# A change to a kernel

A Trainium2 kernel in raw Bass. Each change is traced through the code before it is run; then its result is given, and at the end why.

## The inputs

The reference program's inputs, by name, type and shape:

~~~text
x: float32 [8, 256, 128]
ctx_1024: float32 [8, 512, 128]
mask_1x1xSxS2_ik0: int32 [1, 1, 256, 512]
mask_Bx1x1xS2_if1: int32 [8, 1, 1, 512]
L0_xattn_wq: float32 [128, 128]
L0_xattn_bq: float32 [128]
L0_xattn_wk: float32 [128, 128]
L0_xattn_bk: float32 [128]
L0_xattn_wv: float32 [128, 128]
L0_xattn_bv: float32 [128]
L0_xattn_wo: float32 [128, 128]
L0_xattn_bo: float32 [128]
L0_ffn_W_in: float32 [128, 512]
L0_ffn_b_in: float32 [512]
L0_ffn_W_out: float32 [512, 128]
L0_ffn_b_out: float32 [128]
L1_xattn_wq: float32 [128, 128]
L1_xattn_bq: float32 [128]
L1_xattn_wk: float32 [128, 128]
L1_xattn_bk: float32 [128]
L1_xattn_wv: float32 [128, 128]
L1_xattn_bv: float32 [128]
L1_xattn_wo: float32 [128, 128]
L1_xattn_bo: float32 [128]
L1_ffn_gate_w: float32 [128, 8]
L1_ffn_gate_b: float32 [8]
L1_ffn_w1: float32 [8, 128, 512]
L1_ffn_b1: float32 [8, 512]
L1_ffn_w2: float32 [8, 512, 128]
L1_ffn_b2: float32 [8, 128]
L1_ffn_ws1: float32 [128, 512]
L1_ffn_bs1: float32 [512]
L1_ffn_ws2: float32 [512, 128]
L1_ffn_bs2: float32 [128]
L2_xattn_Wq_w: float32 [128, 128]
L2_xattn_Wq_b: float32 [128]
L2_xattn_Wk_w: float32 [128, 128]
L2_xattn_Wk_b: float32 [128]
L2_xattn_Wv_w: float32 [128, 128]
L2_xattn_Wv_b: float32 [128]
L2_xattn_Wo_w: float32 [128, 128]
L2_xattn_Wo_b: float32 [128]
L2_ffn_ln1_scale: float32 [128]
L2_ffn_ln1_shift: float32 [128]
L2_ffn_wq: float32 [128, 128]
L2_ffn_wk: float32 [128, 128]
L2_ffn_wv: float32 [128, 128]
L2_ffn_wo: float32 [128, 128]
L2_ffn_bo: float32 [128]
L2_ffn_ln2_scale: float32 [128]
L2_ffn_ln2_shift: float32 [128]
L2_ffn_gate_w: float32 [128, 8]
L2_ffn_w1: float32 [8, 128, 256]
L2_ffn_w2: float32 [8, 128, 256]
L2_ffn_w3: float32 [8, 256, 128]
L3_xattn_Wv: float32 [8, 8]
L3_xattn_Wk: float32 [8, 8]
L3_xattn_Wq: float32 [8, 8]
L3_xattn_Wo: float32 [128, 128]
L3_xattn_bo: float32 [128]
L3_ffn_Wr: float32 [8, 128]
L3_ffn_br: float32 [8]
L3_ffn_W1: float32 [8, 512, 128]
L3_ffn_b1: float32 [8, 512]
L3_ffn_W2: float32 [8, 128, 512]
L3_ffn_b2: float32 [8, 128]
L3_ffn_ln_w: float32 [128]
L3_ffn_ln_b: float32 [128]
~~~

## The kernel

This version passes the check below. Parts that the changes do not touch are left out, as marked.

~~~python
from contextlib import ExitStack
import concourse.bass as bass
from concourse import mybir
F32 = mybir.dt.float32
F32R = mybir.dt.float32r
BF16 = mybir.dt.bfloat16
I32 = mybir.dt.int32
U32 = mybir.dt.uint32
ALU = mybir.AluOpType
ACT = mybir.ActivationFunctionType
AX = mybir.AxisListType
B, S, D, SK = 8, 256, 128, 512
H, DH = 16, 8
NT = B * S // 128
QT = S // 128
HG = 4
STRIP = 32
K_ROWS = (1, 1 + 2 * DH, 1 + DH)
Q_ROWS = (1, 1 + DH, 1 + 2 * DH)
MAX_ROW = 1 + 3 * DH
MASK_ROWS = (0, MAX_ROW + 3)
NG = H // HG
TB = 4
NBLK = NT // TB
E = 8
MASKED = -float(2 ** 100)
ROUND = 1.5 * 2 ** 23
A8, A16 = 127.0, 32767.0
# ... lines 29 to 40 left out
BIASED = ("A0", "A1", "A2")
PHASES = ["A0", "F0", "A1", "F1", "A2", "AS", "F2", "A3", "F3"]
def att_counts(ph):
    nkt = ATT[ph]["nk"] // 128
    stats = 2 if ph == "A2" else 1
    return dict(
# ... lines 47 to 51 left out
        rstd_done=stats, mask_conv=1 if ph == "A3" else 0,
# ... lines 53 to 76 left out
        for ph in PHASES:
# ... lines 78 to 82 left out
    def start(self, name, ph):
        return self.base[ph].get(name, 0)
    def at(self, name, ph, b, k=0):
        b = b.b if isinstance(b, Batch) else b
        return self.base[ph].get(name, 0) + b * self.per[ph][name] + (k + 1)
class Batch:
    def __init__(self, off):
        self.b, self.half, self.parity = off, off // 2, off % 2
    def __add__(self, n):
        return Batch(self.b + n)
class Links:
    def __init__(self, eng, sem):
        self.eng, self.sem, self.n = eng, sem, 0
    def __call__(self, ins):
        self.until(self.mark(ins))
    def mark(self, ins):
        self.n += 1
        ins.then_inc(self.sem, 1)
        return self.n
    def until(self, mark):
        self.eng.wait_ge(self.sem, mark)
# ... lines 104 to 106 left out
def build(nc, t, out):
    cnt = Counts()
    with ExitStack() as ctx:
        def sb(name, shape, dt=F32):
            return ctx.enter_context(nc.sbuf_tensor(name, shape, dt))
        def sem(name):
            return ctx.enter_context(nc.semaphore(name))
        sig = {n: sem(n) for n in cnt.names}
        x_tok = sb("x_tok", [128, NT, D])
# ... lines 116 to 121 left out
        q_lo = sb("q_lo", [128, S], F32R)
        kf = sb("kf", [128, SK])
        k_hi = sb("k_hi", [128, SK], F32R)
        k_lo = sb("k_lo", [128, SK], F32R)
# ... lines 126 to 128 left out
        vaug = [sb(f"vaug{p}", [128, 4, H, 32]) for p in range(2)]
        prob = sb("prob", [128, 2, HG, 4 * S])
# ... lines 131 to 137 left out
        junk = sb("junk", [128, 3, SK], BF16)
# ... lines 139 to 148 left out
        w_ffn = sb("w_ffn", [128, 9 * 1024])
# ... lines 150 to 156 left out
        ident = sb("ident", [128, 128])
        ident_b = sb("ident_b", [128, 128], BF16)
        ident_r = sb("ident_r", [128, 128], F32R)
        ones_row = sb("ones_row", [1, SK])
        fixed = sb("fixed", [1, 2, 128])
        iota_e = sb("iota_e", [128, E])
        w_att = {a: sb(f"w_{a}", [128, 4, 128]) for a in ("A0", "A1", "A3")}
# ... lines 164 to 182 left out
        w2 = sb("w2", [128, 2, TB])
        eq = sb("eq", [128, 2, TB, E])
        comb = sb("comb", [128, TB, E + 1])
        combT = kf[0:E + 1, :]
# ... lines 187 to 193 stand in the diff
        awo = sb("awo", [128, 2, 4])
        svec = sb("svec", [128, 8])
        boutb = sb("boutb", [128, D])
        ps_s = [ctx.enter_context(nc.psum_tensor(f"ps_s{i}", [128, 512], F32)) for i in range(3)]
        ps_t = [ctx.enter_context(nc.psum_tensor(f"ps_t{i}", [128, 512], F32)) for i in range(3)]
        ps_h = [*ps_t, ps_s[2]]
        ps_av = ctx.enter_context(nc.psum_tensor("ps_av", [128, 512], F32))
        ps_m = ctx.enter_context(nc.psum_tensor("ps_m", [128, 512], F32))
        scratch = {n: nc.dram_tensor(f"{n}_parts", (2, H * STRIP, w), F32).ap() for n, w in (("q", S), ("k", SK))}
        ctx_in = [sem(f"ctx_in{p}") for p in range(2)]
# ... lines 204 to 210 stand in the diff
        mask_in = sem("mask_in")
        loaded_first = sem("loaded_first")
        bv_widened = sem("bv_widened")
        bias_made = sem("bias_made")
        loaded = sem("loaded")
        bd_loaded = sem("bd_loaded")
        watt_in = {a: sem(f"watt_in_{a}") for a in ("A2", "AS")}
        w_in = {ph: sem(f"w_in_{ph}") for ph in ("F0", "F1", "F2", "F3")}
# ... lines 219 to 231 stand in the diff
            return 16 * 2 * (ATTS.index(ph) * (B // 2) + bt.half + 1)
        def saved(ph, bt):
            return 16 * 3 * (ATTS.index(ph) * (B // 2) + bt.half + 1)
        def context_in(ph, bt):
            n = sum(a != "AS" for a in ATTS[:ATTS.index(ph)])
            return 16 * (n * (B // 2) + bt.half + 1)
        def wait(eng, name, value):
            if not (isinstance(value, int) and value <= 0):
                eng.wait_ge(sig[name], value)
# ... lines 241 to 265 left out
        def later(bt, g, n):
            return bt + (g + n) // NG, (g + n) % NG
        def turns(ph):
            return (E + 1, 3) if ph == "F1" else (E, 2)
        def first_weights(ph, e):
            if ph == "F2":
                return w_ffn[:, 0:4096].rearrange("p (t e f) -> p t e f", t=2, e=E)[:, :, e, :]
            return w_ffn[:, 512 * e:512 * (e + 1)].rearrange("p (t f) -> p t f", t=2)
        def halves(buf):
            return buf.rearrange("p (t f) -> p t f", t=2)
        def kt_of(ph, k):
            if ATT[ph]["nk"] == SK:
                return k
            return k // 2 if k % 2 == 0 else None
# ... lines 280 to 300 stand in the diff
                for i, w in enumerate(("ln1_scale", "ln1_shift", "ln2_scale", "ln2_shift")):
                    sp.dma_start(ln_cols[:, i:i + 1], t[w].rearrange("(d o) -> d o", o=1)).then_inc(loaded, 16)
                for i, w in enumerate(("F1_gate", "F2_gate", "F3_gate")):
                    sp.dma_start(gate[:, i, :], t[w]).then_inc(loaded, 16)
                for i, w in enumerate(("F1_gate_b", "F3_gate_b")):
                    sp.dma_start(gate_bb[:, i, :], t[w].rearrange("(o e) -> o e", o=1).to_broadcast([128, E])).then_inc(loaded, 16)
                for i, w in enumerate(("ln_w", "ln_b")):
                    sp.dma_start(lnw[:, i, :], t[w].rearrange("(o e) -> o e", o=1).to_broadcast([128, D])).then_inc(loaded, 16)
                sp.dma_start(boutb[:, :], t["F0_b2"].rearrange("(o e) -> o e", o=1).to_broadcast([128, D])).then_inc(loaded, 16)
                sp.dma_start(mask_q[:, :, :].bitcast(I32), t["mask_q"].rearrange("(c p) k -> p c k", p=128)).then_inc(loaded, 16)
                sp.dma_start(mask_T_i, t["mask_T"].rearrange("(c p) q -> p c q", p=128)).then_inc(loaded, 16)
                for i, w in enumerate("qkv"):
                    for h in range(H):
                        sp.dma_start(w_att["A3"][DH * h:DH * h + DH, i, DH * h:DH * h + DH], t[f"A3_{w}"]).then_inc(bd_loaded, 16)
            def load_ffn(ph, part):
                done = w_in[ph]
                if ph == "F0":
                    sp.dma_start(w_ffn[:, 0:512], t["F0_w1"]).then_inc(done, 16)
                    sp.dma_start(w_ffn[:, 512:1024].rearrange("p (c d) -> p c d", c=4), t["F0_w2"].rearrange("(c p) d -> p c d", p=128)).then_inc(done, 16)
                    sp.dma_start(b1c[:, 0:4], t["F0_b1"]).then_inc(done, 16)
                    return
                if part == 0:
                    wait(sp, "y_ready", cnt.start("y_ready", ph))
                    wait(sp, "h_done", cnt.start("h_done", ph))
                own = range(2 * part, 2 * part + 2)
                if ph in ("F1", "F3"):
                    ne = 9 if ph == "F1" else 8
                    sp.dma_start(w_ffn[:, 1024 * part:1024 * (part + 1)].rearrange("p (e f) -> p e f", e=2),
                                 t[f"{ph}_w1"][2 * part:2 * part + 2].rearrange("e d f -> d e f")).then_inc(done, 16)
                    for e in own:
                        sp.dma_start(w_ffn[:, 512 * (ne + e):512 * (ne + e + 1)].rearrange("p (c d) -> p c d", c=4), t[f"{ph}_w2"][e].rearrange("(c p) d -> p c d", p=128)).then_inc(done, 16)
                    if part == 0:
                        sp.dma_start(b1c[:, 0:32], t[f"{ph}_b1"]).then_inc(done, 16)
                        sp.dma_start(b2r[0:E, :], t[f"{ph}_b2"]).then_inc(done, 16)
                if ph == "F1" and part == 3:
                    sp.dma_start(w_ffn[:, 4096:4608], t["F1_ws1"]).then_inc(done, 16)
                    sp.dma_start(w_ffn[:, 512 * 17:512 * 18].rearrange("p (c d) -> p c d", c=4), t["F1_ws2"].rearrange("(c p) d -> p c d", p=128)).then_inc(done, 16)
                    sp.dma_start(b1c[:, 32:36], t["F1_bs1"]).then_inc(done, 16)
                    sp.dma_start(b2r[E:E + 1, :], t["F1_bs2"].rearrange("(o d) -> o d", o=1)).then_inc(done, 16)
                if ph == "F2":
                    if part < 2:
                        w = ("F2_w1", "F2_w2")[part]
                        sp.dma_start(w_ffn[:, 2048 * part:2048 * (part + 1)].rearrange("p (e f) -> p e f", e=E), t[w].rearrange("e d f -> d e f")).then_inc(done, 16)
                    for e in own:
                        sp.dma_start(w_ffn[:, 4096 + 256 * e:4096 + 256 * (e + 1)].rearrange("p (c d) -> p c d", c=2), t["F2_w3"][e].rearrange("(c p) d -> p c d", p=128)).then_inc(done, 16)
            def load_context(ph, bt):
                if ph == "AS":
                    return
                p = bt.parity
                sp.dma_start(ctxT[:, p, :], t["ctxT"][bass.ds(bt.b, 1)].rearrange("o d k -> d (o k)")).then_inc(ctx_in[p], 16)
                if ph == "A3":
                    sp.dma_start(mrow_i[:, :], t["mask_k"][bass.ds(bt.b, 1)].to_broadcast([H, SK])).then_inc(mask_in, 16)
# ... lines 353 to 369 left out
            def save_mask(bt):
                p = bt.parity
                wait(sp, "mask_conv", cnt.at("mask_conv", "A3", bt))
                for r in MASK_ROWS:
                    sp.dma_start(scratch["k"][p].rearrange("(h r) w -> h r w", h=H)[:, r, :], mrow[:, p, :]).then_inc(mask_saved[p], 16)
            def load_strips(ph, bt):
# ... lines 376 to 380 left out
                for g in range(NG):
                    sp.dma_start(kst[p][:, g, 0:nk].bitcast(F32), scratch["k"][p][128 * g:128 * (g + 1), 0:nk]).then_inc(stacked[p][g], 16)
                    sp.dma_start(qst[p][:, g, :].bitcast(F32), scratch["q"][p][128 * g:128 * (g + 1), :]).then_inc(stacked[p][g], 16)
            def first_contexts(ph):
                load_context(ph, Batch(0))
                if ph == "A3":
                    wait(sp, "mask_conv", cnt.at("mask_conv", ph, 0))
                load_context(ph, Batch(1))
            def next_context(ph, bt):
                wait(sp, "v_ready", cnt.at("v_ready", ph, bt + -2))
# ... lines 391 to 411 stand in the diff
                    wait(sp, "st_ready", cnt.start("st_ready", ph))
                    save_k(ph, Batch(0))
                    save_q(ph, Batch(0))
                    load_strips(ph, Batch(0))
                    next_context(ph, Batch(2))
                    if ph == "A3":
                        save_mask(Batch(1))
                    save_k(ph, Batch(1))
                    save_q(ph, Batch(1))
                    load_strips(ph, Batch(1))
# ... lines 422 to 442 left out
            for blk in range(NBLK):
                sp.wait_ge(sig["x_new"], cnt.at("x_new", "F3", blk))
                sp.dma_start(out_tiles[:, bass.ds(blk * TB, TB), :], x_tok[:, bass.ds(blk * TB, TB), :]).then_inc(stored, 16)
            sp.wait_ge(stored, 16 * NBLK)
        @block.gpsimd
        def _(pool):
# ... lines 449 to 455 left out
            pool.memset(w_att["A3"][:, 0:3, :], 0.0).then_inc(rows_made, 1)
# ... lines 457 to 469 left out
            pool.memset(comb[:, :, E:E + 1], 1.0).then_inc(setup_pool, 1)
            def power(ph, b, k, first, n):
                pool.wait_ge(sig["var_done"], cnt.at("var_done", ph, b, k))
                pool.tensor_tensor(rstd[:, bass.ds(first, n)], veps[:, bass.ds(first, n)], neg_half[:, 0:n], ALU.pow)\
                    .then_inc(sig["rstd_done"], 1)
# ... lines 475 to 477 left out
            def prepare_masks(bt):
# ... lines 479 to 481 left out
                pool.tensor_scalar(mrow[:, bt.parity, :], mrow_i[:, :], 0.0, MASKED / 2, ALU.is_equal, ALU.mult).then_inc(sig["mask_conv"], 1)
            def saved_last(saves, ph, bt):
                if bt.b:
                    pool.wait_ge(saves[1 - bt.parity], saved(ph, bt + -1))
                elif ph != "A0":
                    pool.wait_ge(saves[1], saved(ATTS[ATTS.index(ph) - 1], Batch(B - 1)))
            def split_k(ph, bt):
# ... lines 489 to 493 left out
                pool.tensor_tensor(k_lo[:, 0:nk], kf[:, 0:nk], k_hi[:, 0:nk].bitcast(F32), ALU.subtract).then_inc(sig["k_lo_done"], 1)
            def split_q(ph, bt):
# ... lines 496 to 499 left out
                pool.tensor_tensor(q_lo[:, :], qf[:, :], q_hi[:, :].bitcast(F32), ALU.subtract).then_inc(sig["q_lo_done"], 1)
            def split_maxima(ph, bt, g):
                buf = g % 2
                neg, rest = (m[:, buf, :].rearrange("p (q j) -> p q j", q=QT) for m in (mx, mrest))
                part = [mpart[:, buf, :, MAX_ROW + c:MAX_ROW + c + STRIP * (HG - 1) + 1:STRIP] for c in range(3)]
                pool.wait_ge(sig["max_done"], cnt.at("max_done", ph, bt, 8 * g + 7))
                wait(pool, "mt_ready", cnt.at("mt_ready", ph, bt, g) - 2)
                link(pool.tensor_copy(part[0], neg))
                link(pool.tensor_tensor(rest, neg, part[0], ALU.subtract))
                link(pool.tensor_copy(part[1], rest))
# ... lines 510 to 516 stand in the diff
                    ins = pool.tensor_scalar(xn[:, q, :], src[:, n, :], means[:, n:n + 1], rstd[:, n:n + 1], ALU.subtract, ALU.mult)
                ins.then_inc(sig["xn_done"], 1)
            def normalise_inner(ph, bt):
                pool.wait_ge(sig["rstd_done"], cnt.at("rstd_done", ph, bt, 0))
                for q in range(QT):
                    n = bt.b * QT + q
                    ins = pool.tensor_scalar(y_tok[:, n, :], x_tok[:, n, :], means[:, n:n + 1], rstd[:, n:n + 1], ALU.subtract, ALU.mult)
                ins.then_inc(sig["inner_done"], 1)
            def add_bias(ph, bt):
                dst = (y_tok if ph == "AS" else x_tok)[:, bt.b * QT:(bt.b + 1) * QT, :]
                wait(pool, "bias_ready", cnt.at("bias_ready", ph, 0))
                wait(pool, "xn_done", cnt.at("xn_done", ph, bt))
                pool.tensor_tensor(dst, dst, bo_bc[:, ATTS.index(ph) % 2:ATTS.index(ph) % 2 + 1, :].to_broadcast([128, QT, D]), ALU.add)\
                    .then_inc(sig["bias_in"], 1)
            def attention(ph):
                b0, b1 = Batch(0), Batch(1)
                if ph != "AS":
                    if ph == "A3":
                        prepare_masks(b0)
                    normalise_batch(ph, b0)
# ... lines 537 to 542 stand in the diff
                        split_maxima(ph, b0, g)
                def result_power(bt):
                    power(ph, bt, 0, bt.b * QT, QT)
                    if ph in ("A0", "A2"):
                        normalise_inner(ph, bt)
                def body(bt, first, last):
                    nph, nbt = following(ph, bt, 2)
                    for g in range(NG):
# ... lines 551 to 580 left out
            def experts(ph):
                ne, turn = turns(ph)
                def low_weights(blk, e):
                    wh, wl = w_parts[e % turn]
                    pool.wait_ge(sig["wh_done"], cnt.at("wh_done", ph, blk, e))
                    pool.tensor_tensor(halves(wl), first_weights(ph, e), halves(wh.bitcast(F32)), ALU.subtract).then_inc(sig["wl_done"], 1)
                def low_tokens(blk):
                    pool.wait_ge(sig["fxt_read"], cnt.at("fxt_read", ph, blk))
                    pool.tensor_tensor(x_lo[:, :], xfT[:, :], x_hi[:, :].bitcast(F32), ALU.subtract).then_inc(sig["xl_done"], 1)
# ... lines 590 to 598 left out
                pool.wait_ge(w_in[ph], W_PARTS[ph] * 16)
                for e in range(turn):
                    low_weights(0, e)
                low_tokens(0)
# ... lines 603 to 614 stand in the diff
                elif ph == "F0":
                    for i in range(2):
                        pool.wait_ge(max_given, i + 1)
                        pool.partition_all_reduce(aall[:, i:i + 1], amx[:, i:i + 1], 128, bass.bass_isa.ReduceOp.absmax).then_inc(max_all, 1)
                    for blk in range(NBLK):
# ... lines 620 to 623 left out
        def _(act):
            def exponentials(ph, bt, g, n):
# ... lines 626 to 631 left out
                nc.scalar.activation(row[:, S * kt:S * kt + w], ps_t[TURN[unit(ph, g, n) % 8]][:, 0:w], ACT.Exp).then_inc(sig["exp_done"], 1)
            def misc(what, ph, bt):
                nk = ATT[ph]["nk"]
                if what == "XT":
# ... lines 636 to 638 left out
                    if ph == "AS":
                        nc.scalar.activation(xnT[:, :], ps_m[:, 0:S], ACT.Identity, bias=ln_cols[:, 1:2],
                                             scale=ln_cols[:, 0:1]).then_inc(sig["xt_read"], 1)
                    else:
                        nc.scalar.activation(xnT[:, :], ps_m[:, 0:S], ACT.Copy).then_inc(sig["xt_read"], 1)
                elif what == "Q":
                    wait(act, "q_ready", cnt.at("q_ready", ph, bt))
                    wait(act, "q_lo_done", cnt.at("q_lo_done", ph, bt) - 1)
                    nc.scalar.activation(qf[:, :], ps_m[:, 0:S], ACT.Identity, bias=b_att[ph][:, 0:1],
                                         scale=ATT[ph]["scale"]).then_inc(sig["q_read"], 1)
                elif what == "K":
                    wait(act, "k_ready", cnt.at("k_ready", ph, bt))
                    wait(act, "k_lo_done", cnt.at("k_lo_done", ph, bt) - 1)
# ... lines 652 to 657 stand in the diff
                elif what == "ONT":
                    wait(act, "ont_ready", cnt.at("ont_ready", ph, bt))
                    wait(act, "o_ready", cnt.at("o_ready", ph, bt) - 1)
                    nc.scalar.activation(o_nT[:, :], ps_m[:, 0:S], ACT.Copy).then_inc(sig["ont_read"], 1)
            def read_values(ph, bt, g):
# ... lines 663 to 665 left out
                nc.scalar.activation(avs[:, g, :], ps_av[:, 0:S], ACT.Copy).then_inc(sig["av_read"], 1)
            def maxima_T(ph, bt, g):
                wait(act, "mt_ready", cnt.at("mt_ready", ph, bt, g))
                nc.scalar.activation(qmx[:, g % 2, :], ps_m[:, 0:S], ACT.Copy).then_inc(sig["mt_read"], 1)
            def attention(ph):
                b0 = Batch(0)
                if ph != "AS":
                    if ph in BIASED:
                        wait(act, "bias_in", cnt.start("bias_in", ph))
# ... lines 675 to 680 stand in the diff
                    vph, vbt = following(ph, bt, 1)
                    table = slots(nph or ph)
                    for g in range(NG):
                        nxt = unit_after(ph, bt, last, g, 1)
# ... lines 685 to 717 left out
            def quantised_ffn():
# ... lines 719 to 722 left out
                def body(blk):
                    for c in range(4):
                        wait(act, "h_ready", cnt.at("h_ready", ph, blk, c))
                        nc.scalar.activation(hid[:, c, bass.ds(blk * 512, 512)], ps_h[c][:, :],
                                             ACT.Gelu, bias=b1c[:, c:c + 1], scale=svec[:, c:c + 1]).then_inc(sig["h_done"], 1)
                for blk in range(NBLK):
                    body(blk)
            def experts(ph):
                ne, turn = turns(ph)
                def high_weights(e):
                    nc.scalar.activation(halves(w_parts[e % turn][0]), first_weights(ph, e), ACT.Copy).then_inc(sig["wh_done"], 1)
# ... lines 734 to 752 left out
                act.wait_ge(w_in[ph], W_PARTS[ph] * 16)
# ... lines 754 to 759 left out
            act.wait_ge(loaded_first, 16 * N_FIRST)
            act.wait_ge(setup_pool, 1)
# ... lines 762 to 772 left out
        def _(pe):
# ... lines 774 to 789 left out
            def scores_T(ph, bt, g, n, c):
# ... lines 791 to 799 left out
                dst = bank[:, S * c:S * (c + 1) - seen(ph, kt)]
                mm = pe.matmul(dst, kst[p][strip, g, kt * 128:(kt + 1) * 128], qmx[strip, g % 2, seen(ph, kt):],
                               start=mask in (None, "keys") or mask == "causal" and c == 0, stop=mask in (None, "keys") or mask == "full" and c == 1)
                if mask == "causal" and c == 1:
                    mm = pe.matmul(bank[:, :].rearrange("p (c s) -> p c s", c=2)[:, :, 0:128], ident_b[:, :],
                                   caus_T[:, 0:1, 0:128].to_broadcast([128, 2, 128]), start=False, stop=True)
                if c == 1:
                    mm.then_inc(sig["st_ready"], 1)
            def full_mask(ph, bt, g, n):
                turn, kp = unit(ph, g, n) % 8, n // HG
                wait(pe, "exp_done", cnt.at("exp_done", ph, bt, unit(ph, g, n)) - BACK[turn])
                pe.matmul(ps_t[TURN[turn]][:, :].rearrange("p (c s) -> p c s", c=2), ident_b[:, :], mask_T[:, 2 * kp:2 * kp + 2, :],
                          start=True, stop=False)
# ... lines 813 to 818 stand in the diff
                wait(pe, "exp_done", cnt.at("exp_done", ph, bt, unit(ph, g, HG * (kt // 2) + HG - 1)))
                buf = g % 2
                for j in range(HG):
                    mm = pe.matmul(ps_av[32 * j:32 * j + 32, q0:S], vaug[p][:, kt, HG * g + j, :],
                                   prob[:, buf, j, S * kt:S * (kt + 1) - q0], start=(kt == 0), stop=(kt == nkt - 1))
                mm.then_inc(sig["av_ready"], 1)
            def maxima_T(ph, bt, g):
                take_misc("mt_read", cnt.at("mt_read", ph, bt, g))
                wait(pe, "msplit", cnt.at("msplit", ph, bt, g))
                pe.matmul(ps_m[:, 0:S], ident_r[:, :], qst[bt.parity][:, g, :], start=True, stop=False)
                for q in range(QT):
                    mm = pe.matmul(ps_m[:, 128 * q:128 * (q + 1)], mpart[:, g % 2, q, :], ident_b[:, :], start=False, stop=q == QT - 1)
                mm.then_inc(sig["mt_ready"], 1)
            def output_bias(ph):
                take_misc("bias_ready", cnt.at("bias_ready", ph, 0))
                mm = pe.matmul(ps_m[:, 0:D], ones_row[:, 0:128], bo_att[ph][:, :], start=True, stop=ph not in BIASED)
                if ph in BIASED:
                    pe.wait_ge(bv_widened, BIASED.index(ph) + 1)
                    mm = pe.matmul(ps_m[:, 0:D], bv_wide[:, :], w_att[ph][:, 3, :], start=False, stop=True)
                mm.then_inc(bias_made, 1)
            def misc(what, ph, bt):
                nk, p = ATT[ph]["nk"], bt.parity
                w = w_att[ph]
                if what == "XT":
                    take_misc("xt_read", cnt.at("xt_read", ph, bt))
                    wait(pe, "xn_done", cnt.at("xn_done", ph, bt))
                    for q in range(QT):
                        mm = pe.transpose(ps_m[:, 128 * q:128 * (q + 1)], xn[:, q, :], ident[:, :])
                    mm.then_inc(sig["xt_ready"], 1)
                elif what == "Q":
                    take_misc("q_read", cnt.at("q_read", ph, bt))
                    wait(pe, "xt_read", cnt.at("xt_read", ph, bt))
                    pe.matmul(ps_m[:, 0:S], w[:, 0, :], xnT[:, :], start=True, stop=True).then_inc(sig["q_ready"], 1)
# ... lines 852 to 859 left out
                elif what == "V":
                    take_misc("v_read", cnt.at("v_read", ph, bt))
                    for kt in range(nk // 128):
                        src = (xnT if ph == "AS" else ctxT[:, p, :])
                        mm = pe.matmul(ps_m[:, 128 * kt:128 * (kt + 1)], src[:, 128 * kt:128 * (kt + 1)], w[:, 2, :],
                                       start=True, stop=True)
                    mm.then_inc(sig["v_ready"], 1)
                elif what in ("AVT0", "AVT1"):
                    q = int(what[-1])
                    take_misc("on_done", cnt.at("on_done", ph, bt, q))
                    wait(pe, "av_read", cnt.at("av_read", ph, bt, NG - 1))
                    for g in range(NG):
                        mm = pe.transpose(ps_m[:, 128 * g:128 * (g + 1)], avs[:, g, 128 * q:128 * (q + 1)], ident[:, :])
                    mm.then_inc(sig["avt_ready"], 1)
                elif what == "ONT":
                    take_misc("ont_read", cnt.at("ont_read", ph, bt))
                    wait(pe, "on_done", cnt.at("on_done", ph, bt, 1))
                    for q in range(QT):
                        mm = pe.transpose(ps_m[:, 128 * q:128 * (q + 1)], o_n[:, q, :], ident[:, :])
                    mm.then_inc(sig["ont_ready"], 1)
                elif what == "O":
                    take_misc("x_new", cnt.at("x_new", ph, bt))
                    wait(pe, "ont_read", cnt.at("ont_read", ph, bt))
                    for q in range(QT):
                        dst = ps_m[:, 128 * q:128 * (q + 1)]
                        mm = pe.matmul(dst, o_nT[:, 128 * q:128 * (q + 1)], w[:, 3, :], start=True, stop=True)
                    mm.then_inc(sig["o_ready"], 1)
            def attention(ph):
# ... lines 888 to 891 left out
                if ph == "A2":
                    for a in watt_in:
                        pe.wait_ge(watt_in[a], 64)
                b0 = Batch(0)
                for what in () if ph == "AS" else ("K", "XT", "Q", "V"):
                    misc(what, ph, b0)
# ... lines 898 to 910 stand in the diff
                    nph, nbt = following(ph, bt, 2)
                    vph, vbt = following(ph, bt, 1)
                    table = slots(nph or ph)
                    for g in range(NG):
# ... lines 915 to 917 left out
                        for k in range(4):
                            kt = kt_of(ph, k)
                            for half in range(2):
                                if ph == "A2" and half == 0:
# ... lines 922 to 953 left out
            def turn_block(ph, blk):
                wait(pe, "xn_done", cnt.at("xn_done", ph, blk))
                for q in range(TB):
                    mm = pe.transpose(ps_m[:, 128 * q:128 * (q + 1)], xf[:, q, :], ident[:, :])
                mm.then_inc(sig["fxt_ready"], 1)
            def quantised_ffn():
# ... lines 960 to 970 left out
                def output(blk, p):
# ... lines 972 to 974 left out
                    for q in range(TB):
                        for c in range(4):
                            mm = pe.matmul(ps_s[p][:, 128 * q:128 * (q + 1)], hq[:, c, 128 * q:128 * (q + 1)],
                                           w_ffn[:, 512 + 128 * c:512 + 128 * (c + 1)], start=(c == 0), stop=(c == 3))
                    mm.then_inc(sig["y_ready"], 1)
                for blk in range(NBLK):
                    output(blk, blk % 2)
            def experts(ph):
# ... lines 983 to 986 left out
                def first_product(blk, e):
                    w_hi, w_lo = w_parts[e % turn]
                    wait(pe, "wl_done", cnt.at("wl_done", ph, blk, e))
                    for n, (w, x) in enumerate(((w_lo, x_hi), (w_hi, x_hi), (w_hi, x_lo))):
                        if e == 0 and n == 2:
                            wait(pe, "xl_done", cnt.at("xl_done", ph, blk))
                        for c in range(4):
# ... lines 994 to 996 left out
                            mm = pe.matmul(ps_h[c][:, :], w[:, 128 * c:128 * (c + 1)], x[:, :], start=(n == 0), stop=(n == 2))
                            if n == 2:
                                mm.then_inc(sig["h_ready"], 1)
                def second_product(blk, n, e):
# ... lines 1001 to 1008 left out
                    for q in range(TB):
                        dst = ps_s[n % 2][:, 128 * q:128 * (q + 1)]
                        if bias:
                            mm = pe.matmul(dst, combT[:, 128 * q:128 * (q + 1)] if ph == "F1" else combT[0:E, 128 * q:128 * (q + 1)],
                                           b2r[:, :] if ph == "F1" else b2r[0:E, :], start=True, stop=e is None)
                        for c in range(nc_h if e is not None else 0):
                            w2c = w_ffn[:, w2_at + 128 * (nc_h * e + c):w2_at + 128 * (nc_h * e + c + 1)]
                            mm = pe.matmul(dst, h[:, c, 128 * q:128 * (q + 1)], w2c,
                                           start=(c == 0 and not bias), stop=(c == nc_h - 1))
                    mm.then_inc(sig["y_ready"], 1)
                def body(blk, last):
# ... lines 1020 to 1022 left out
                    for q in range(TB):
                        mm = pe.matmul(ps_av[:, E * q:E * (q + 1)], xfT[:, 128 * q:128 * (q + 1)], gate[:, gi, :], start=True, stop=True)
                    mm.then_inc(sig["lg_ready"], 1)
                    for e in range(ne):
                        if e + 1 < ne:
                            first_product(blk, e + 1)
                        if e == 5 and ph != "F2":
                            wait(pe, "comb_done", cnt.at("comb_done", ph, blk))
                            for q in range(TB):
                                mm = pe.transpose(ps_av[0:E + 1, 128 * q:128 * (q + 1)], comb[:, q, :], ident[:, :])
                            mm.then_inc(sig["ct_ready"], 1)
# ... lines 1034 to 1038 left out
                pe.wait_ge(w_in[ph], W_PARTS[ph] * 16)
# ... lines 1040 to 1045 left out
            pe.matmul(ps_t[1][:, :], fixed[:, 1, :], ones_row[:, :], start=True, stop=True).then_inc(rows_made, 1)
            pe.wait_ge(setup_pool, 1)
            pe.wait_ge(loaded_first, 16 * N_FIRST)
            for ph in PHASES:
                if ph == "A3":
                    pe.wait_ge(bd_loaded, 16 * 3 * H)
# ... lines 1052 to 1059 left out
        def _(dve):
# ... lines 1061 to 1074 left out
            def keep_statistics(first, n):
                link.until(since["aggregate"])
                dve.tensor_scalar(veps[:, bass.ds(first, n)], mv[:, 0:n, 1], EPS, None, ALU.add)
                dve.tensor_copy(means[:, bass.ds(first, n)], mv[:, 0:n, 0]).then_inc(sig["var_done"], 1)
            def all_statistics(srcs, first):
                statistics(0, srcs)
                statistics(1, srcs)
                keep_statistics(first, len(srcs))
# ... lines 1083 to 1087 left out
            def result_statistics(ph, bt, step):
# ... lines 1089 to 1093 left out
                    statistics(0, tiles_y if ph == "AS" else tiles)
# ... lines 1095 to 1098 left out
                elif step == 3 and ph in ("A0", "A2"):
                    wait(dve, "inner_done", cnt.at("inner_done", ph, bt))
                    if ph == "A0":
                        since["inner"] = link.mark(dve.tensor_reduce(amx_b[:, bt.b:bt.b + 1], y_tok[:, first:first + QT, :], AX.XY, ALU.max,
                                                                     apply_absolute_value=True))
# ... lines 1104 to 1109 left out
            def output_bias(ph):
# ... lines 1111 to 1113 left out
                dve.tensor_copy(bo_bc[:, n % 2, :], ps_m[:, 0:D]).then_inc(sig["bias_ready"], B)
            def maximum(ph, bt, g, i):
# ... lines 1116 to 1122 left out
                if mask in (None, "keys"):
                    dve.tensor_reduce(mx[:, buf, i:i + 1], src, AX.X, ALU.max, negate=True).then_inc(sig["max_done"], 1)
# ... lines 1125 to 1128 left out
            def misc(what, ph, bt):
                if what in ("AVT0", "AVT1"):
                    q = int(what[-1])
                    wait(dve, "avt_ready", cnt.at("avt_ready", ph, bt, q))
                    src = ps_m[:, :].rearrange("p (h r) -> p h r", h=H)
                    link(dve.reciprocal(rsum[:, :].rearrange("p (h o) -> p h o", o=1), src[:, :, DH:DH + 1]))
                    dve.tensor_tensor(o_n[:, q, :].rearrange("p (h d) -> p h d", h=H), src[:, :, 0:DH],
                                      rsum[:, :].rearrange("p (h o) -> p h o", o=1).to_broadcast([128, H, DH]), ALU.mult)\
                       .then_inc(sig["on_done"], 1)
                elif what == "O":
                    wait(dve, "o_ready", cnt.at("o_ready", ph, bt))
                    wait(dve, "bias_in", cnt.at("bias_in", ph, bt))
# ... lines 1141 to 1158 stand in the diff
                link(dve.tensor_scalar(awo[:, 1, :], awo[:, 1, :], A8, None, ALU.mult))
                link(dve.tensor_tensor(w2v, w2v, awo[:, 1, :].rearrange("p (c o) -> p c o", o=1).to_broadcast([128, 4, D]), ALU.mult))
                link(dve.tensor_scalar(w2w, w2w, ROUND, ROUND, ALU.add, ALU.subtract))
                link(dve.tensor_scalar(w2w, w2w, -A8 - 1.0, A8, ALU.max, ALU.min))
                link(dve.tensor_scalar(awo[:, 0, :], awo[:, 0, :], 1.0 / A8, None, ALU.mult))
                link(dve.tensor_tensor(w2v, w2v, awo[:, 0, :].rearrange("p (c o) -> p c o", o=1).to_broadcast([128, 4, D]), ALU.mult))
                link(dve.memset(amx[:, :], 0.0))
            def convert_rest():
                dve.wait_ge(loaded, 16 * N_LOADED)
                for a in ("A1", "A2"):
                    dve.tensor_scalar(b_att[a][:, 0:1], b_att[a][:, 0:1], ATT[a]["scale"], None, ALU.mult).then_inc(bias_scaled, 1)
                dve.tensor_scalar(mask_q[:, :, :], mask_q[:, :, :].bitcast(I32), 0.0, MASKED, ALU.is_equal, ALU.mult)
                link(dve.tensor_scalar(mask_T[:, :, :], mask_T_i, 0.0, MASKED, ALU.is_equal, ALU.mult))
            def attention(ph):
                b0 = Batch(0)
                wait(dve, "x_new", cnt.start("x_new", ph))
                wait(dve, "rstd_done", cnt.start("rstd_done", ph))
# ... lines 1176 to 1212 left out
            def quantised_ffn():
# ... lines 1214 to 1225 left out
                dve.tensor_scalar(svec[:, 0:4], svec[:, 0:4], svec[:, 5:6], None, ALU.mult).then_inc(svec_done, 1)
                def quantise_x(blk):
                    wait(dve, "fxt_ready", cnt.at("fxt_ready", ph, blk) - 1)
                    rounded(xf[:, :, :], y_tok[:, bass.ds(blk * TB, TB), :], svec[:, 4:5]).then_inc(sig["xn_done"], 1)
# ... lines 1230 to 1243 left out
                def quantise_h(blk, p):
                    hq = w_ffn[:, 1024 + 2048 * p:1024 + 2048 * (p + 1)].rearrange("p (c s) -> p c s", c=4)
                    wait(dve, "y_ready", cnt.at("y_ready", ph, blk) - 2)
                    rounded(hq, hid[:, :, bass.ds(blk * 512, 512)], svec[:, 4:5]).then_inc(sig["hq_done"], 1)
                def add(blk, p):
# ... lines 1249 to 1254 left out
                    dve.tensor_tensor(dst, dst, acc[:, :, :], ALU.add).then_inc(sig["x_new"], 1)
# ... lines 1256 to 1262 left out
            def experts(ph):
# ... lines 1264 to 1273 left out
                def gates(blk):
# ... lines 1275 to 1286 left out
                    dve.tensor_tensor(dlt[:, :], top[:, :, 1], top[:, :, 0], ALU.subtract).then_inc(sig["lg_read"], 1)
# ... lines 1288 to 1298 left out
                    dve.tensor_tensor(comb[:, :, 0:E], eq[:, 0, :, :], eq[:, 1, :, :], ALU.add).then_inc(sig["comb_done"], 1)
                    wait(dve, "comb_done", cnt.at("comb_done", ph, blk))
                def gated(blk, e):
                    h = prob[:, e % 2, :, :].rearrange("p j s -> p (j s)")[:, 0:2048].rearrange("p (c s) -> p c s", c=4)
                    wait(dve, "h_ready", cnt.at("h_ready", ph, blk, 4 * e + 3))
                    for c in range(2):
                        wait(dve, "h_done", cnt.at("h_done", ph, blk, 2 * e + c))
                        dve.tensor_tensor(h[:, c, :], ps_h[2 + c][:, :], h[:, 2 + c, :], ALU.mult).then_inc(sig["g_done"], 1)
# ... lines 1307 to 1322 left out
                def result(blk, n_last):
# ... lines 1324 to 1328 left out
                    if ph == "F3":
# ... lines 1330 to 1333 left out
                        dve.tensor_scalar(vepsb[:, :], mvb[:, :, 1], 1e-12, None, ALU.add).then_inc(sig["var2_done"], 1)
# ... lines 1335 to 1340 left out
                    dve.tensor_tensor(dst, dst, acc[:, :, :], ALU.add).then_inc(sig["x_new"], 1)
# ... lines 1342 to 1344 left out
                def body(blk, last):
# ... lines 1346 to 1348 left out
                    for e in range(ne):
                        if ph == "F2" and e + 1 < ne:
                            gated(blk, e + 1)
                        if e == 5 and ph != "F2":
                            wait(dve, "ct_ready", cnt.at("ct_ready", ph, blk))
                            dve.tensor_copy(combT[:, :], ps_av[0:E + 1, :]).then_inc(sig["ct_read"], 1)
# ... lines 1355 to 1360 left out
                wait(dve, "x_new", cnt.start("x_new", ph))
                wait(dve, "rstd_done", cnt.start("rstd_done", ph))
                norm(0)
                for blk in range(NBLK - 1):
# ... lines 1365 to 1385 stand in the diff
                elif ph == "F0":
                    quantised_ffn()
                else:
# ... lines 1389 to 1418 left out
    for ph, pre in (("A0", "L0_xattn_w{}"), ("A1", "L1_xattn_w{}"), ("A2", "L2_xattn_W{}_w")):
        for w in "qkvo":
            t[f"{ph}_{w}"] = c(a[pre.format(w)].T)
    for ph, pre in (("A0", "L0_xattn_b{}"), ("A1", "L1_xattn_b{}"), ("A2", "L2_xattn_W{}_b")):
# ... lines 1423 to 1438 left out
~~~

## The check

Each version is built for the chip and then run in the instruction-level simulator with its race detector on. The run must end, and the outputs must be finite and agree with the reference within bounds. A version can fail by a data race, a semaphore race, a deadlock, NaN or inf, wrong values, a read of memory that it has not written, or a refusal by the build. The simulator fills memory that was never written with NaN and refuses most reads of bytes that still belong to an earlier tile.

## Change 1, to the kernel above

~~~diff
--- before.py
+++ after.py
@@ -187,7 +187,9 @@
         b1c = sb("b1c", [128, 9 * 4])
         b2r = sb("b2r", [E + 1, D])
         lnw = sb("lnw", [128, 2, D])
+        rows_k, rows_q = prob[:, 1, 3, 0:SK], prob[:, 1, 3, SK:SK + S]
         amx = sb("amx", [128, 8])
+        aw1 = sb("aw1", [128, 2, 4])
         amx_b = sb("amx_b", [128, B])
         aall = sb("aall", [128, 8])
         awq = w_ffn[:, 5120:5632]
@@ -204,7 +206,7 @@
         q_saved = [sem(f"q_saved{p}") for p in range(2)]
         k_saved = [sem(f"k_saved{p}") for p in range(2)]
         stacked = [[sem(f"stacked{p}_{g}") for g in range(NG)] for p in range(2)]
-        strips_filled = sem("strips_filled")
+        strips_filled = [sem(f"strips_filled{p}") for p in range(2)]
         rows_made = sem("rows_made")
         rows_filled = sem("rows_filled")
         mask_saved = [sem(f"mask_saved{p}") for p in range(2)]
@@ -219,13 +221,16 @@
         setup_pool = sem("setup_pool")
         pool_chain = sem("pool_chain")
         dve_chain = sem("dve_chain")
-        col_absmax = sem("col_absmax")
-        w_cols = sem("w_cols")
+        w1_across = sem("w1_across")
+        w1_rounded = sem("w1_rounded")
+        w1_turned = sem("w1_turned")
+        w1_back = sem("w1_back")
+        vaug_set = sem("vaug_set")
         max_given = sem("max_given")
         max_all = sem("max_all")
         svec_done = sem("svec_done")
         bias_scaled = sem("bias_scaled")
-        x_loaded = sem("x_loaded")
+        x_loaded = [sem(f"x_loaded{p}") for p in range(2)]
         stored = sem("stored")
         ATTS = [p for p in PHASES if p in ATT]
         def loads_until(ph, bt):
@@ -280,21 +285,21 @@
         block = ctx.enter_context(nc.Block())
         @block.sync
         def _(sp):
-            sp.dma_start(x_tok[:, :, :], t["x"].rearrange("b (q p) d -> p (b q) d", p=128)).then_inc(x_loaded, 16)
+            x_tiles = t["x"].rearrange("b (q p) d -> p (b q) d", p=128)
             def load_attention(a, done):
                 for i, w in enumerate("qkvo"):
-                    if a in ("A0", "A1") or a == "A3" and w == "o":
+                    if a == "A0" and w != "k" or a == "A1" or a == "A3" and w == "o":
                         sp.dma_start(w_att[a][:, i, :], t[f"{a}_{w}"]).then_inc(done, 16)
                 if a in BIASED:
                     for i, w in enumerate("qkv"):
                         sp.dma_start(b_att[a][:, i:i + 1], t[f"{a}_b{w}"].rearrange("(d o) -> d o", o=1)).then_inc(done, 16)
                 sp.dma_start(bo_att[a][:, :], t[f"{a}_bo"].rearrange("(o d) -> o d", o=1)).then_inc(done, 16)
-            load_attention("A0", loaded_first)
-            sp.wait_ge(rows_filled, 2)
-            for p in range(2):
-                for n, fill, w in (("q", q_lo, S), ("k", k_lo, SK)):
-                    rest = scratch[n][p].rearrange("(g r) w -> r g w", g=NG)
-                    sp.dma_start(rest, fill[:, 0:w].bitcast(F32).rearrange("r (o w) -> r o w", o=1).to_broadcast([128, NG, w])).then_inc(strips_filled, 16)
+            def fill_rows(p):
+                for n, fill, w in (("q", rows_q, S), ("k", rows_k, SK)):
+                    rest = scratch[n][p].rearrange("(h r) w -> r h w", h=H)
+                    for r0, r1 in ((0, 1), (MAX_ROW, STRIP)):
+                        sp.dma_start(rest[r0:r1], fill[r0:r1, :].rearrange("r (o w) -> r o w", o=1).to_broadcast([r1 - r0, H, w]))\
+                          .then_inc(strips_filled[p], 16)
             def load_rest():
                 for a in ("A1", "A2", "AS", "A3"):
                     load_attention(a, loaded)
@@ -391,21 +396,31 @@
                 if ph == "A3":
                     wait(sp, "mask_conv", cnt.at("mask_conv", ph, bt + -1))
                 load_context(ph, bt)
+            sp.dma_start(w_att["A0"][:, 1, :], t["A0_k"]).then_inc(loaded_first, 16)
+            load_context("A0", Batch(0))
+            sp.dma_start(x_tok[:, 0:TB, :], x_tiles[:, 0:TB, :]).then_inc(x_loaded[0], 16)
+            load_attention("A0", loaded_first)
+            sp.wait_ge(rows_filled, 2)
+            fill_rows(0)
+            load_ffn("F0", 0)
+            sp.dma_start(x_tok[:, TB:NT, :], x_tiles[:, TB:NT, :]).then_inc(x_loaded[1], 16)
+            load_context("A0", Batch(1))
+            fill_rows(1)
             for ph in PHASES:
                 if ph not in ATT:
                     continue
                 if ph != "AS":
                     if ph != "A0":
                         wait(sp, "v_ready", cnt.start("v_ready", ph))
-                    first_contexts(ph)
+                        first_contexts(ph)
                     if ph in ("A1", "A2"):
                         wait(sp, "o_ready", cnt.start("o_ready", ph))
                         a = {"A1": "A2", "A2": "AS"}[ph]
                         for i, w in enumerate("qkvo"):
                             sp.dma_start(w_att[a][:, i, :], t[f"{a}_{w}"]).then_inc(watt_in[a], 16)
                     if ph == "A0":
-                        load_ffn("F0", 0)
-                        sp.wait_ge(strips_filled, 16 * 4)
+                        for p in range(2):
+                            sp.wait_ge(strips_filled[p], 16 * 4)
                     if ph == "A3":
                         wait(sp, "max_done", cnt.start("max_done", ph))
                         save_mask(Batch(0))
@@ -510,7 +525,10 @@
                 pool.tensor_tensor(part[2], rest, part[1], ALU.subtract).then_inc(sig["msplit"], 1)
             def normalise_batch(ph, bt):
                 src = y_tok if ph == "AS" else x_tok
-                wait(pool, "rstd_done", cnt.start("rstd_done", ph) if ph != "AS" else cnt.at("rstd_done", "A2", bt, 1))
+                if ph == "AS":
+                    wait(pool, "rstd_done", cnt.at("rstd_done", "A2", bt, 1))
+                else:
+                    wait(pool, "rstd_done", bt.b // 2 + 1 if ph == "A0" else cnt.start("rstd_done", ph))
                 wait(pool, "xt_ready", cnt.at("xt_ready", ph, bt) - 1)
                 for q in range(QT):
                     n = bt.b * QT + q
@@ -537,6 +555,8 @@
                     split_k(ph, b0)
                     split_q(ph, b0)
                     normalise_batch(ph, b1)
+                    if ph == "A0":
+                        set_values(1)
                     if ph == "A3":
                         prepare_masks(b1)
                     for g in range(2):
@@ -603,12 +623,17 @@
                 for blk in range(NBLK - 1):
                     body(blk, False)
                 body(NBLK - 1, True)
-            for blk in range(NBLK):
+            def first_power(blk):
                 pool.wait_ge(sig["var_done"], blk + 1)
                 pool.tensor_tensor(rstd[:, TB * blk:TB * (blk + 1)], veps[:, TB * blk:TB * (blk + 1)], neg_half[:, :], ALU.pow)\
                     .then_inc(sig["rstd_done"], 1)
-            pool.wait_ge(w_in["F0"], 48)
-            pool.partition_all_reduce(awq[:, :], w_ffn[:, 0:512], 128, bass.bass_isa.ReduceOp.absmax).then_inc(col_absmax, 1)
+            def set_values(p):
+                link(pool.memset(vaug[p][:, :, :, :], 0.0))
+                pool.memset(vaug[p][:, :, :, DH:DH + 1], 1.0).then_inc(vaug_set, 1)
+            first_power(0)
+            set_values(0)
+            for blk in range(1, NBLK):
+                first_power(blk)
             for ph in PHASES:
                 if ph in ATT:
                     attention(ph)
@@ -652,6 +677,8 @@
                     nc.scalar.activation(kf[:, 0:nk], ps_m[:, 0:nk], ACT.Identity, bias=b_att[ph][:, 1:2]).then_inc(sig["k_read"], 1)
                 elif what == "V":
                     wait(act, "v_ready", cnt.at("v_ready", ph, bt))
+                    if ph == "A0" and bt.b < 2:
+                        act.wait_ge(vaug_set, bt.b + 1)
                     nkt = nk // 128
                     nc.scalar.activation(vaug[bt.parity][:, 0:nkt, :, 0:DH], ps_m[:, 0:nk].rearrange("p (k h d) -> p k h d", k=nkt, h=H),
                                          ACT.Copy).then_inc(sig["v_read"], 1)
@@ -675,6 +702,9 @@
                         nc.scalar.activation(bv_wide[:, :], ident[:, :], ACT.Identity, bias=b_att[ph][:, 2:3], scale=0.0).then_inc(bv_widened, 1)
                     for what in ("K", "XT", "Q", "V"):
                         misc(what, ph, b0)
+                    if ph == "A0":
+                        act.wait_ge(w1_turned, 1)
+                        nc.scalar.activation(w_ffn[:, 0:512], ps_av[:, :], ACT.Copy).then_inc(w1_back, 1)
                     maxima_T(ph, b0, 0)
                 def body(bt, first, last):
                     nph, nbt = following(ph, bt, 2)
@@ -813,6 +843,8 @@
             def values(ph, bt, g, kt):
                 p, nkt, q0 = bt.parity, ATT[ph]["nk"] // 128, seen(ph, kt)
                 if kt == 0:
+                    if (ph, bt.b, g) == ("A0", 0, 0):
+                        pe.wait_ge(w1_back, 1)
                     wait(pe, "av_read", cnt.at("av_read", ph, bt, g) - 1)
                     if g == 0:
                         wait(pe, "v_read", cnt.at("v_read", ph, bt))
@@ -898,13 +930,18 @@
                 for a in {"A2": ("A2", "AS"), "AS": ()}.get(ph, (ph,)):
                     output_bias(a)
                 if ph == "A0":
-                    pe.wait_ge(col_absmax, 1)
+                    pe.wait_ge(w_in["F0"], 48)
                     for c in range(4):
-                        mm = pe.matmul(ps_av[:, c:c + 1], awq[0:1, 128 * c:128 * (c + 1)], ones_row[:, 0:1], start=True, stop=True)
-                    mm.then_inc(w_cols, 1)
+                        mm = pe.transpose(ps_av[:, 128 * c:128 * (c + 1)], w_ffn[:, 128 * c:128 * (c + 1)], ident[:, :])
+                    mm.then_inc(w1_across, 1)
                 for g in range(0 if ph == "AS" else 2):
                     for i in range(8):
                         scores(ph, b0, g, i)
+                        if ph == "A0" and (g, i) == (0, 2):
+                            pe.wait_ge(w1_rounded, 1)
+                            for c in range(4):
+                                mm = pe.transpose(ps_av[:, 128 * c:128 * (c + 1)], awq[:, 128 * c:128 * (c + 1)], ident[:, :])
+                            mm.then_inc(w1_turned, 1)
                         if (g, i) == (1, 4):
                             maxima_T(ph, b0, 0)
                 def body(bt, first, last):
@@ -1141,18 +1178,19 @@
                     dst = (y_tok if ph == "AS" else x_tok)[:, bass.ds(bt.b * QT, QT), :]
                     dve.tensor_tensor(dst, ps_m[:, 0:S].rearrange("p (q d) -> p q d", q=QT), dst, ALU.add).then_inc(sig["x_new"], 1)
             def quantise_weights():
-                w1, w2w = w_ffn[:, 0:512], w_ffn[:, 512:1024]
+                w2w = w_ffn[:, 512:1024]
                 w2v = w2w.rearrange("p (c d) -> p c d", c=4)
                 dve.wait_ge(w_in["F0"], 48)
-                dve.wait_ge(col_absmax, 1)
-                dve.wait_ge(w_cols, 1)
-                link(dve.tensor_scalar(svec[:, 0:4], ps_av[:, 0:4], 1e-8, 1.0 / A8, ALU.max, ALU.mult))
-                link(dve.tensor_scalar(awq[:, :], awq[:, :], 1e-8, None, ALU.max))
-                link(dve.reciprocal(awq[:, :], awq[:, :]))
-                link(dve.tensor_scalar(awq[:, :], awq[:, :], A8, None, ALU.mult))
-                link(dve.tensor_tensor(w1, w1, awq[:, :], ALU.mult))
-                link(dve.tensor_scalar(w1, w1, ROUND, ROUND, ALU.add, ALU.subtract))
-                link(dve.tensor_scalar(w1, w1, -A8 - 1.0, A8, ALU.max, ALU.min))
+                dve.wait_ge(w1_across, 1)
+                w1_t, awq_t = (w.rearrange("p (c d) -> p c d", c=4) for w in (ps_av[:, :], awq))
+                link(dve.tensor_reduce(aw1[:, 0, :], w1_t, AX.X, ALU.max, apply_absolute_value=True))
+                link(dve.tensor_scalar(aw1[:, 0, :], aw1[:, 0, :], 1e-8, None, ALU.max))
+                link(dve.reciprocal(aw1[:, 1, :], aw1[:, 0, :]))
+                link(dve.tensor_scalar(aw1[:, 1, :], aw1[:, 1, :], A8, None, ALU.mult))
+                dve.tensor_scalar(svec[:, 0:4], aw1[:, 0, :], 1.0 / A8, None, ALU.mult)
+                link(dve.tensor_tensor(awq_t, w1_t, aw1[:, 1, :].rearrange("p (c o) -> p c o", o=1).to_broadcast([128, 4, D]), ALU.mult))
+                link(dve.tensor_scalar(awq, awq, ROUND, ROUND, ALU.add, ALU.subtract))
+                dve.tensor_scalar(awq, awq, -A8 - 1.0, A8, ALU.max, ALU.min).then_inc(w1_rounded, 1)
                 link(dve.tensor_reduce(awo[:, 0, :], w2v, AX.X, ALU.max, apply_absolute_value=True))
                 link(dve.tensor_scalar(awo[:, 0, :], awo[:, 0, :], 1e-8, None, ALU.max))
                 link(dve.reciprocal(awo[:, 1, :], awo[:, 0, :]))
@@ -1365,21 +1403,19 @@
                     body(blk, False)
                 body(NBLK - 1, True)
             dve.wait_ge(rows_made, 2)
-            dve.tensor_copy(q_lo[:, :], ps_t[0][:, 0:S]).then_inc(rows_filled, 1)
-            dve.tensor_copy(k_lo[:, :], ps_t[1][:, :]).then_inc(rows_filled, 1)
-            dve.wait_ge(x_loaded, 16)
-            for blk in range(NBLK):
-                all_statistics([x_tok[:, TB * blk + q, :] for q in range(TB)], blk * TB)
-            for p in range(2):
-                link(dve.memset(vaug[p][:, :, :, :], 0.0))
-                link(dve.memset(vaug[p][:, :, :, DH:DH + 1], 1.0))
-            dve.memset(junk[:, :, :], 0.0)
+            dve.tensor_copy(rows_q, ps_t[0][:, 0:S]).then_inc(rows_filled, 1)
+            dve.tensor_copy(rows_k, ps_t[1][:, :]).then_inc(rows_filled, 1)
+            dve.wait_ge(x_loaded[0], 16)
+            all_statistics([x_tok[:, q, :] for q in range(TB)], 0)
             dve.wait_ge(loaded_first, 16 * N_FIRST)
             dve.tensor_scalar(b_att["A0"][:, 0:1], b_att["A0"][:, 0:1], ATT["A0"]["scale"], None, ALU.mult).then_inc(bias_scaled, 1)
-            dve.wait_ge(setup_pool, 1)
             for name, n in cnt.credit.items():
                 if name not in ("var_done", "rstd_done"):
                     dve.sem_inc(sig[name], n)
+            dve.wait_ge(x_loaded[1], 16)
+            for blk in range(1, NBLK):
+                all_statistics([x_tok[:, TB * blk + q, :] for q in range(TB)], blk * TB)
+            dve.wait_ge(setup_pool, 1)
             for ph in PHASES:
                 if ph in ATT:
                     attention(ph)
~~~

### Trace

1. Inventory, in diff order.
- New `rows_k`, `rows_q` are views of `prob[:, 1, 3, ...]`; new `aw1` is [128, 2, 4].
- `strips_filled` and `x_loaded` become pairs. `col_absmax` and `w_cols` go; `w1_across`, `w1_rounded`, `w1_turned`, `w1_back`, `vaug_set` come.
- SP: x is loaded in two parts, A0's k weight comes first, `fill_rows` writes only rows 0 and 25..31 per head, and the F0 load and both A0 contexts move up.
- Pool: `normalise_batch` waits by block; `set_values` sets `vaug`; the partition reduce goes.
- ACT: V waits for `vaug_set`; `ps_av` is copied to `w_ffn[:, 0:512]`.
- PE: two sets of four transposes into `ps_av`; `values` waits for `w1_back`.
- DVE: w1 is quantised in transposed form; row copies go to `prob`; credits move before the second statistics part; the `vaug` and `junk` memsets go.

2. Views of `prob`. Its last dimension is 4*256 = 1024, and `rows_q` ends at 512+256 = 768, inside. Could an exponential overwrite them while the fill DMAs read? SP waits for `strips_filled[p]` >= 64 for both p before `save_k` and `load_strips`. Scores need the strips, the maxima need the scores, and `exponentials` needs the maxima, so the exp writes are behind both fills. Writer first: DVE's two copies increment `rows_filled`, and SP waits for 2.

3. Are all scratch rows written? K_ROWS = (1, 17, 9) and Q_ROWS = (1, 9, 17), each DH = 8 rows: 1..24. The fill writes (0,1) and (25,32), so 32 rows are covered. Previously partitions r, 32+r, 64+r and 96+r filled rows of the same r in four heads; now partition r serves all 16. That needs `fixed` to have period 32; `prob` partitions 0..31 are head 0's strip. The lines making `fixed` are left out, but the rows are per strip in every other use (`MAX_ROW + c ... :STRIP`).
Shapes: `rest[r0:r1]` is [1 or 7, 16, w], and the source broadcasts to the same. Two tensors times two ranges is four DMAs, 64 per p, equal to the wait. A repeated source is allowed. Fills precede saves through that wait, so DRAM is ordered too.

4. SP counts. `load_attention("A0")` skips only k, which is loaded separately on `loaded_first`, so the total is unchanged. `load_context` for batches 0 and 1 runs once each, because `first_contexts` now sits under `ph != "A0"`. `load_ffn("F0", 0)` runs once, giving 48. All helpers are defined above the moved calls. `rows_filled` needs `rows_made` 2, which comes from Pool and PE setup without any x dependency, so no loop arises. `load_rest` still follows, so A3's memset is still before its block loads.

5. Statistics by block. NT = 16, TB = 4, NBLK = 4. Block 0 covers tiles 0..3, which are batches 0 and 1. `bt.b // 2 + 1` gives 1,1,2,2,3,3,4,4: correct. Pool runs all four `first_power` calls before `attention`, so each of these is met on its own queue. Those wait for `var_done` 1..4, and DVE makes 2..4 after `x_loaded[1]`. Thus Pool's `add_bias` into `x_tok` also follows the second load. DVE's own `wait(dve, "rstd_done", start)` remains.

6. Earlier credits. Could a credit release an engine onto unset bytes? PE and ACT wait for `setup_pool` themselves, and DVE waits before attention. PE's use of `ps_t` after DVE's row copies runs through `rows_filled`, SP and the strips. `var_done` and `rstd_done` are excluded from the credits, so no wait on them changes its source. The credits come before DVE's attention work, which the others' first increments follow.

7. `vaug`. In `set_values`, `link` orders the zero memset before the ones memset; the latter increments `vaug_set`. ACT's V for batch 0 waits for 1 and for batch 1 waits for 2. The GPSIMD page warns that Pool's program order is no barrier between cores, and here both memsets touch the same partitions and a chain wait also stands between them. Pool reaches `set_values(1)` after `normalise_batch(b1)`, which needs PE's XT for batch 0 only. PE reads `vaug` after `v_read`. Closed.

8. w1 quantisation. PE waits for 48, transposes four [128,128] fp32 blocks into one 2 KiB bank, and increments `w1_across`. `ident` is set by `setup_pool`. DVE reduces [128,4,128] over X to [128,4]; partition f of chunk c then holds the absmax of column 128c+f, which is what `ps_av[:, c]` held before through the small matmuls. Scale, rounding and clamp are the same formulas. Each dependent pair has a `link` between: reduce, max, reciprocal, multiply, product, round, clamp. The unlinked `svec` write only reads `aw1[:, 0, :]`, and a later DVE link sits before its next use. The product has one PSUM input, which is legal.

9. Bank order on `ps_av`. PE's second writes wait for `w1_rounded`, after DVE's last PSUM read. ACT waits for `w1_turned`. `values` at ("A0", 0, 0), kt 0, waits for `w1_back` before PE overwrites. ACT's write of `w_ffn[:, 0:512]` follows PE's first reads through the chain, and PE's later F0 reads follow the `w1_back` wait. `awq` at 5120..5631 lies past both hq buffers, which end at 5120. No collision.

10. Is there a cycle? PE stops after scores (0,2) for `w1_rounded`. DVE must reach `quantise_weights` without needing score (0,3). The call stands in lines 1176 to 1212 or nearby, left out. Three `ps_s` banks let scores 0..2 issue before any maximum is consumed, which fits a call before the maxima; the printed lines do not prove it.
ACT stops after V of batch 0 and before `maxima_T`; PE's matching `maxima_T` is at (1,4), later. K and Q evacuations are already issued by ACT, so the strips arrive. PE's `output_bias` needs `v_read`, also before the ACT stop. No printed cycle.

11. Removed memset of `junk`. It is bf16 [128, 3, 512]; its uses are in left-out lines. An output-only scratch needs no fill; a reader would read memory that was never written. Nothing printed reads it. The old contents of `q_lo` and `k_lo` are needed only by the old fills, and Pool writes both before SP saves them. `aw1` adds 32 bytes per partition.

12. Weighing: no fault follows from printed lines. The riskiest new access is ACT's copy of `ps_av` into `w_ffn`, closed by `act.wait_ge(w1_turned, 1)` and `pe.wait_ge(w1_back, 1)`. The remaining doubts are the unseen call place of `quantise_weights` (deadlock) and unseen readers of `junk`. The forecast is a pass.

Verdict before the run: it passes the check (chance of passing: 80 in 100).

### Result

The version passed the check. It also gave the right result on a Trainium2 chip.

## Why change 1 passed

A near version failed with a semaphore race:

~~~text
SemaphoreRace: SP (I-70) increments semaphore 197:x_loaded from 16 to 32 and is not ordered after DVE (I-24361)'s wait for it >= 16, which can be met by SP (I-54) (incremented it to 16) and also by this update: on hardware the wait may pass after either.
~~~

From that version to this one:

~~~diff
--- before.py
+++ after.py
@@ -231,5 +231,5 @@
         svec_done = sem("svec_done")
         bias_scaled = sem("bias_scaled")
-        x_loaded = sem("x_loaded")
+        x_loaded = [sem(f"x_loaded{p}") for p in range(2)]
         stored = sem("stored")
         ATTS = [p for p in PHASES if p in ATT]
@@ -399,10 +399,10 @@
             sp.dma_start(w_att["A0"][:, 1, :], t["A0_k"]).then_inc(loaded_first, 16)
             load_context("A0", Batch(0))
-            sp.dma_start(x_tok[:, 0:TB, :], x_tiles[:, 0:TB, :]).then_inc(x_loaded, 16)
+            sp.dma_start(x_tok[:, 0:TB, :], x_tiles[:, 0:TB, :]).then_inc(x_loaded[0], 16)
             load_attention("A0", loaded_first)
             sp.wait_ge(rows_filled, 2)
             fill_rows(0)
             load_ffn("F0", 0)
-            sp.dma_start(x_tok[:, TB:NT, :], x_tiles[:, TB:NT, :]).then_inc(x_loaded, 16)
+            sp.dma_start(x_tok[:, TB:NT, :], x_tiles[:, TB:NT, :]).then_inc(x_loaded[1], 16)
             load_context("A0", Batch(1))
             fill_rows(1)
@@ -1406,5 +1406,5 @@
             dve.tensor_copy(rows_q, ps_t[0][:, 0:S]).then_inc(rows_filled, 1)
             dve.tensor_copy(rows_k, ps_t[1][:, :]).then_inc(rows_filled, 1)
-            dve.wait_ge(x_loaded, 16)
+            dve.wait_ge(x_loaded[0], 16)
             all_statistics([x_tok[:, q, :] for q in range(TB)], 0)
             dve.wait_ge(loaded_first, 16 * N_FIRST)
@@ -1413,5 +1413,5 @@
                 if name not in ("var_done", "rstd_done"):
                     dve.sem_inc(sig[name], n)
-            dve.wait_ge(x_loaded, 32)
+            dve.wait_ge(x_loaded[1], 16)
             for blk in range(1, NBLK):
                 all_statistics([x_tok[:, TB * blk + q, :] for q in range(TB)], blk * TB)
~~~

The easiest place to break is the load of `x_tok`, now cut in two. SP issues tiles 0..3, then tiles 4..15, and DVE starts statistics on the first part while the second may be in flight. Between the two loads SP waits only for `rows_filled`. DVE raises `rows_filled` before its own x wait, so nothing puts the second load's increment after that wait or after the first load's increment.

The declaration `x_loaded = [sem(f"x_loaded{p}") for p in range(2)]` keeps it right. Each load increments its own semaphore, and DVE waits for 16 on `x_loaded[0]`, then 16 on `x_loaded[1]`. Each wait has one DMA that can meet it.

The near version put both loads on one `x_loaded`, with waits for 16 and 32. Its message names SP (I-70), which raises it from 16 to 32, as unordered after DVE's (I-24361) wait for 16; SP (I-54) or I-70 could meet that wait.

The rule behind the message: a wait must not be reachable by a second update that is ordered neither after the wait nor after the updates it counts. The Trainium skill's DMA page gives the chip reason: up to 16 engines each add 1, so the later DMA's early completions can fill the count while the earlier one has not fully landed. The near version has no chip run shown.

The trace in hindsight. The forecast was right, but the trace missed the main risk: step 1 lists `x_loaded` as a pair and step 5 uses `x_loaded[1]`, yet no step asks why one semaphore would fail. Step 12 ranks another access first.

Step 3 is false in "`prob` partitions 0..31 are head 0's strip": `values` contracts `prob` with `vaug` over keys, so its partitions are keys; for the fill, 0..31 merely hold the filler rows of one strip.

Step 3's period of 32, step 8's `ident`, step 10's call place and `take_misc` order, and step 11's `junk` readers rest on left-out lines. The pass shows no deadlock and no unwritten read there in the simulated run. The chip result shows it ran correctly once there.

To carry over. When one DMA is split in two so that a consumer can start on the first part, check whether both parts increment one semaphore and whether anything orders the second increment after the wait for the first or after the first increment; if nothing does, each part in flight needs its own.
